# A change to a kernel

A Trainium2 kernel in Tile for eight cores. Each change is traced through the code before it is run; then its result is given, and at the end why.

## The inputs

From the reference program:

~~~python
kernel_name = 'mk_conv_seq_d2_conv_nchw256_492b0d'
~~~

The reference program's inputs, by name, type and shape, before any split over the cores:

~~~text
x: bfloat16 [16, 256, 32, 32]
L0_conv_w_qkv: bfloat16 [768, 256]
L0_conv_w_proj: bfloat16 [256, 256]
L0_conv_b_proj: bfloat16 [256]
L0_conv_g1: bfloat16 [256]
L0_conv_beta1: bfloat16 [256]
L0_conv_g2: bfloat16 [256]
L0_conv_beta2: bfloat16 [256]
L0_conv_w1: bfloat16 [1024, 256]
L0_conv_b1: bfloat16 [1024]
L0_conv_w2: bfloat16 [256, 1024]
L0_conv_b2: bfloat16 [256]
L1_conv_wf: bfloat16 [32, 256]
L1_conv_bf: bfloat16 [32]
L1_conv_wg: bfloat16 [32, 256]
L1_conv_bg: bfloat16 [32]
L1_conv_wh: bfloat16 [32, 256]
L1_conv_bh: bfloat16 [32]
L1_conv_wv: bfloat16 [256, 32]
L1_conv_bv: bfloat16 [256]
L1_conv_gamma: bfloat16 [1]
~~~

## The kernel

This version passes the check below. Lines that stand in the diff are not repeated here, as marked.

~~~python
from concourse import mybir
from concourse.masks import make_identity
from concourse.kernels.custom_comms.mesh import tile_mesh_allgather_device
F32 = mybir.dt.float32
F32R = mybir.dt.float32r
F16 = mybir.dt.float16
BF16 = mybir.dt.bfloat16
AF = mybir.ActivationFunctionType
OP = mybir.AluOpType
AX = mybir.AxisListType
SHIFT = 32.0
SCALE = 32.0 ** -0.5
def input_shard_spec():
    return {"x": (("core_a", "core_b", "hbm"), None, None, None)}
def kernel(tc, ins, outs):
    nc = tc.nc
    nc.scalar.preload_act_table_set("natural_log_exp_and_others")
    with (
        tc.sbuf_pool(name="const", bufs=1) as cp,
        tc.sbuf_pool(name="end", bufs=1) as ep,
        tc.psum_pool(name="ps", bufs=1) as pp,
    ):
        k = Kernel(tc, nc, ins, outs, cp, None, pp)
        k.ob = [ep.tile([128, 2, 1024], BF16, name="ob%d" % i) for i in range(2)]
        with tc.sbuf_pool(name="work", bufs=1) as k.wp:
            k.build()
        with tc.sbuf_pool(name="gat", bufs=1) as k.wp:
            k.gather()
def drain(g):
    for _ in g:
        pass
class Feed:
    def __init__(self, *gens):
        self.gens = list(gens)
    def step(self, n=1):
        for _ in range(n):
            while self.gens:
                try:
                    next(self.gens[0])
                    break
                except StopIteration:
                    self.gens.pop(0)
    def drain(self):
        while self.gens:
            self.step()
class Kernel:
    def __init__(self, tc, nc, ins, outs, cp, wp, pp):
        self.tc, self.nc, self.ins, self.out = tc, nc, ins, outs[0]
# ... lines 49 to 55 stand in the diff
        return self.wp.tile(shape, dt, name=tag, tag=tag, bufs=bufs)
    def ps_s(self):
# ... lines 58 to 67 stand in the diff
        drain(self.stats(0))
        self.wqkv([0, 2])
        drain(self.qk(0, 0))
# ... lines 71 to 85 stand in the diff
        self.wqkv([1, 3])
        yield
        yield from self.qk(0, 1)
    def rest1(self):
        self.vscale(1)
        for pr in range(3):
            yield from self.vproj(1, pr)
    def load(self):
        nc, ins, ct, wt = self.nc, self.ins, self.ct, self.wt
        na = wt("y", [128, 2048], BF16, 2)
        nc_ = wt("y", [128, 2048], BF16, 2)
        nb = wt("hr", [128, 4096], BF16, 1)
        def part(t, a, b, c):
            return t[:, a : a + b * c].rearrange("p (b c) -> p b c", b=b)
        self.wq_n = part(na, 0, 6, 256)
        self.wp_n = part(na, 1536, 2, 256)
        gb = part(nc_, 0, 4, 256)
        self.w1_n = part(nb, 0, 8, 256)
        self.w2_n = part(nb, 2048, 2, 1024)
        self.g1b, self.be1b, self.g2b, self.be2b = (gb[:, j, :] for j in range(4))
        self.x = [ct("x%d" % i, [128, 2, 1024], BF16) for i in range(2)]
        for k in range(2):
            nc.sync.dma_start(
                self.x[0][:, k, :], ins["x"][0, 128 * k : 128 * k + 128, :, :].rearrange("p a b -> p (a b)")
            )
        nc.scalar.dma_start(self.g1b, ins["L0_conv_g1"][:].partition_broadcast(128))
        for j in (0, 2, 4):
            nc.scalar.dma_start(
                self.wq_n[:, j : j + 2, :],
                ins["L0_conv_w_qkv"][128 * j : 128 * j + 256, :].rearrange("(j p) c -> p j c", p=128),
            )
        for t, n in ((self.be1b, "beta1"), (self.g2b, "g2"), (self.be2b, "beta2")):
            nc.sync.dma_start(t, ins["L0_conv_" + n][:].partition_broadcast(128))
        for k in range(2):
            nc.sync.dma_start(
                self.x[1][:, k, :], ins["x"][1, 128 * k : 128 * k + 128, :, :].rearrange("p a b -> p (a b)")
            )
        nc.sync.dma_start(self.wp_n, ins["L0_conv_w_proj"][:, :].rearrange("(j p) c -> p j c", p=128))
        nc.sync.dma_start(self.w1_n, ins["L0_conv_w1"][:, :].rearrange("(j p) c -> p j c", p=128))
        nc.sync.dma_start(self.w2_n, ins["L0_conv_w2"][:, :].rearrange("(j p) c -> p j c", p=128))
        self.wfgh_n = ct("wfgh_n", [32, 3, 256], BF16)
        for j, n in enumerate("fgh"):
            nc.sync.dma_start(self.wfgh_n[:, j, :], ins["L1_conv_w" + n][:, :])
        self.wv_n = ct("wv_n", [128, 2, 32], BF16)
        nc.sync.dma_start(self.wv_n[:], ins["L1_conv_wv"][:, :].rearrange("(j p) c -> p j c", p=128))
    def consts(self):
        nc, ct, ins = self.nc, self.ct, self.ins
        self.vinit()
        self.id32 = ct("id32", [128, 128], F32)
        make_identity(nc, self.id32[:])
        onesf = ct("onesf", [128, 128], F32)
        nc.vector.memset(onesf[:], 1.0 / 256.0)
        self.ones_b = ct("ones_b", [128, 128], BF16)
        nc.vector.tensor_copy(self.ones_b[:], onesf[:])
        self.ones_r = ct("ones_r", [128, 128], F32R)
        nc.vector.tensor_copy(self.ones_r[:], onesf[:])
        self.one1 = ct("one1", [128, 2], F32)
# ... lines 143 to 157 stand in the diff
        self.wqh = ct("wqh", [128, 2, 768], F16)
        self.wql = ct("wql", [128, 2, 768], F16)
        self.wmean = ct("wmean", [128, 6], F32)
    def wqkv(self, js):
        nc, wt = self.nc, self.wt
        for j in js:
            wg = wt("wg", [128, 256], F32, 2)
            m = self.wmean[:, j : j + 1]
            nc.vector.scalar_tensor_tensor(
                wg[:], self.wq_n[:, j, :], 1.0, self.g1b, op0=OP.mult, op1=OP.mult, accum_out=m
            )
            nc.vector.tensor_scalar(m, m, -1.0 / 256.0, None, op0=OP.mult)
            nc.vector.tensor_scalar(wg[:], wg[:], m, None, op0=OP.add)
            if j not in (2, 3):
                wb = wt("wb", [128, 256], F32, 1)
                nc.vector.scalar_tensor_tensor(
                    wb[:], self.wq_n[:, j, :], 1.0, self.be1b, op0=OP.mult, op1=OP.mult,
                    accum_out=self.bqkv[:, j : j + 1],
                )
            p = self.ps_f()
            for k in range(2):
                nc.tensor.transpose(p[:, 128 * k : 128 * k + 128], wg[:, 128 * k : 128 * k + 128], self.id32[:])
            pv = p[:, 0:256].rearrange("p (k c) -> p k c", k=2)
            cs = slice(128 * j, 128 * j + 128)
            nc.scalar.copy(self.wqh[:, :, cs], pv)
            nc.vector.tensor_tensor(self.wql[:, :, cs], pv, self.wqh[:, :, cs], op=OP.subtract)
    def prep2(self):
        nc, ct, wt = self.nc, self.ct, self.wt
        self.vf = ct("vf", [128, 32], F32)
        nc.vector.tensor_copy(self.vf[:], self.vecs[:])
        self.idb = ct("idb", [128, 128], BF16)
        nc.vector.tensor_copy(self.idb[:], self.id32[:])
        self.idr = ct("idr", [128, 128], F32R)
        nc.vector.tensor_copy(self.idr[:], self.id32[:])
        yield
        self.w1T = ct("w1T", [128, 2, 1024], F16)
        self.b1 = ct("b1", [128, 8], F32)
        m1 = ct("m1", [128, 8], F32)
        for j in range(8):
            wb = wt("wb", [128, 256], F32, 1)
            wg = wt("wg", [128, 256], F32, 2)
            nc.vector.scalar_tensor_tensor(
                wb[:], self.w1_n[:, j, :], 1.0, self.be2b, op0=OP.mult, op1=OP.mult, accum_out=self.b1[:, j : j + 1]
            )
            m = m1[:, j : j + 1]
            nc.vector.scalar_tensor_tensor(
                wg[:], self.w1_n[:, j, :], 1.0, self.g2b, op0=OP.mult, op1=OP.mult, accum_out=m
            )
            nc.vector.tensor_scalar(m, m, -1.0 / 256.0, None, op0=OP.mult)
            nc.vector.tensor_scalar(wg[:], wg[:], m, None, op0=OP.add)
            yield
            p = self.ps_f()
            for k in range(2):
                nc.tensor.transpose(p[:, 128 * k : 128 * k + 128], wg[:, 128 * k : 128 * k + 128], self.id32[:])
            nc.vector.tensor_copy(
                self.w1T[:, :, 128 * j : 128 * j + 128], p[:, 0:256].rearrange("p (k c) -> p k c", k=2)
            )
            yield
        nc.vector.tensor_tensor(self.b1[:], self.b1[:], self.vf[:, 2:10], op=OP.add)
        self.w2T = ct("w2T", [128, 8, 256], BF16)
        yield from self.trans_bf(self.w2_n, 2, 8, self.w2T)
        self.wpT = ct("wpT", [128, 2, 256], F32R)
        yield from self.trans_bf(self.wp_n, 2, 2, self.wpT)
        bv = ct("bv", [128, 2, 2], F32R)
        nc.vector.tensor_copy(bv[:], self.bqkv[:, 4:6].unsqueeze(2).to_broadcast([128, 2, 2]))
        self.bproj = ct("bproj", [128, 2], F32)
        for m in range(2):
            p = self.ps_f()
            for k in range(2):
# ... lines 227 to 233 stand in the diff
            for j in range(3):
                nc.tensor.transpose(
                    p[:, 96 * k + 32 * j : 96 * k + 32 * j + 32],
# ... lines 237 to 244 stand in the diff
        p = self.ps_f()
        for j in range(2):
            nc.tensor.transpose(p[0:32, 128 * j : 128 * j + 128], wvg[:, j, :], self.id32[:])
        self.wvT = ct("wvT", [32, 256], F32R)
        nc.vector.tensor_copy(self.wvT[:], p[0:32, 0:256])
        bh = ct("bh", [32, 2], F32R)
        nc.vector.tensor_copy(bh[:], self.vf[0:32, 16:17].to_broadcast([32, 2]))
        yield
        self.cb = ct("cb", [128, 2], F32)
        for m in range(2):
            p = self.ps_f()
            self.mm(p[:, 0:2], self.wvT[:, 128 * m : 128 * m + 128], bh[:])
            nc.vector.scalar_tensor_tensor(
                self.cb[:, m : m + 1], self.vf[:, 12 + m : 13 + m], self.vf[:, 17:18], p[:, 0:1],
                op0=OP.mult, op1=OP.add,
            )
            yield
    def trans_bf(self, src, nj, nk, dst):
        nc = self.nc
        for k0 in range(0, nk, 4):
            ks = min(4, nk - k0)
            p = self.ps_f(BF16)
            for k in range(ks):
                for j in range(nj):
                    c = 128 * (k * nj + j)
                    nc.tensor.transpose(
                        p[:, c : c + 128], src[:, j, 128 * (k0 + k) : 128 * (k0 + k) + 128], self.idb[:]
                    )
            nc.vector.tensor_copy(
                dst[:, k0 : k0 + ks, :], p[:, 0 : 128 * ks * nj].rearrange("p (k c) -> p k c", k=ks)
# ... lines 275 to 293 stand in the diff
        rs = self.rs[i] = wt("rstd", [128, 1024], F32, 2)
        for n in range(2):
            c = slice(512 * n, 512 * n + 512)
            sq = wt("sqh", [128, 2, 512], F32R, 1)
            for k in range(2):
                if i == 0:
# ... lines 300 to 306 stand in the diff
        x, rs = self.x[i], self.rs[i]
        qd, kd = [], []
        for a in range(2):
            qd.append(wt("qp", [128, 1024], F32R, 5))
            kd.append(wt("kp", [128, 1024], F32R, 5))
            self.q[i, 2 * g + a], self.k[i, 2 * g + a] = qd[a], kd[a]
        kk = wt("t4", [128, 1024], F32R, 4)
        hi = wt("t4", [128, 1024], F32R, 4)
        lo = wt("t4", [128, 1024], F32R, 4)
        t = wt("t4", [128, 1024], F32, 4)
        b = self.bqkv[:, g : g + 1]
        def spread(dst, row, src, eng):
            for a in range(2):
                for h in range(2):
                    p0 = 64 * a + 32 * h
# ... lines 322 to 343 stand in the diff
        for t in self.v:
            nc.gpsimd.memset(t[:].bitcast(F32), 0.0)
            nc.gpsimd.memset(t[:, :, 64:96].bitcast(F32), 1.0)
            nc.gpsimd.memset(t[:, :, 192:224].bitcast(F32), 1.0)
    def vscale(self, i):
        nc = self.nc
        rs = self.rs[i]
        pt = self.ps_f()
        for j in range(8):
            nc.tensor.matmul(
                pt[:, 2 * j : 2 * j + 2], rs[0:1, 128 * j : 128 * j + 128], self.one1[0:1, :], start=True, stop=True
            )
        self.rt = self.wt("rt", [128, 8, 2], F32, 1)
        nc.vector.tensor_copy(self.rt[:], pt[:, 0:16].rearrange("p (j c) -> p j c", j=8))
# ... lines 358 to 458 stand in the diff
        c = slice(512 * n, 512 * n + 512)
# ... lines 460 to 572 stand in the diff
        nc = self.nc
        ev = self.wt("ev", [128, 8, 2048], BF16, 1)
        for i in range(2):
            tile_mesh_allgather_device(
                self.tc, ev[:], self.ob[i][:].rearrange("p m n -> p (m n)"), "R p f -> S p R f",
                replica_groups=[list(range(8))],
            )
            for r in range(8):
                nc.sync.dma_start(
                    self.out[2 * r + i, :, :, :].rearrange("(m p) a b -> p m (a b)", p=128),
                    ev[:, r, :].rearrange("p (m n) -> p m n", m=2),
                )
~~~

## The check

Each version is built for the chip and then run in the instruction-level simulator with its race detector on. The run must end, and the outputs must be finite and agree with the reference within bounds. A version can fail by a data race, a semaphore race, a deadlock, NaN or inf, wrong values, a read of memory that it has not written, or a refusal by the build. The simulator fills memory that was never written with NaN and refuses most reads of bytes that still belong to an earlier tile. Tile gives a tile its slot at its first write; tiles of one tag take their slots in the order in which the code first writes them, while other ready work may be reordered; a deadlock over slots is found when the kernel is built.

## Change 1, to the kernel above

~~~diff
--- before.py
+++ after.py
@@ -49,7 +49,8 @@
         self.cp, self.wp, self.pp = cp, wp, pp
         self.q, self.k, self.rs = {}, {}, {}
         self.o, self.y, self.y2 = {}, {}, {}
-        self.fast_tail = False
+        self.fa, self.ga, self.hs = {}, {}, {}
+        self.units, self.wide = [], False
     def ct(self, name, shape, dt):
         return self.cp.tile(shape, dt, name=name)
     def wt(self, tag, shape, dt, bufs):
@@ -58,10 +59,22 @@
         return self.pp.tile([128, 1024], F32, name="s", tag="s", bufs=2)
     def ps_a(self):
         return self.pp.tile([128, 1024], F32, name="acc", tag="acc", bufs=1)
+    def pair(self):
+        if self.wide:
+            t = self.ps_s()
+            return t[:, 0:512], t[:, 512:1024]
+        return self.ps_f()[:], self.ps_f()[:]
     def ps_f(self, dt=F32):
         return self.pp.tile([128, 512 if dt == F32 else 1024], dt, name="f", tag="f", bufs=2)
     def mm(self, out, l, r, start=True, stop=True):
         self.nc.tensor.matmul(out, l, r, start=start, stop=stop)
+    def mm2(self, o0, o1, t0, t1, start=True, stop=True):
+        n = len(t0)
+        for ph, (a, b, ta, tb) in enumerate(((o0, o1, t0, t1), (o1, o0, t1, t0))):
+            for j in range(n):
+                first, last = ph == 0 and j == 0 and start, ph == 1 and j == n - 1 and stop
+                for out, (l, r), p in ((a, ta[j], 0), (b, tb[j], 64)):
+                    self.mm(out, l[p : p + 64], r[p : p + 64], first, last)
     def build(self):
         self.load()
         self.consts()
@@ -71,15 +84,27 @@
         self.wqkv([4, 5])
         self.vscale(0)
         drain(self.vproj(0, 0))
-        feed = Feed(self.rest0(), self.stats(1), self.qk(1, 0), self.prep2(), self.qk(1, 1), self.rest1())
-        feed2 = Feed(self.vproj(1, 3), self.ffn(0, 0), self.ffn(0, 1), self.l1(0))
-        feed3 = Feed(self.ffn(1, 0))
-        units = [(0, pr, qh) for pr in range(4) for qh in range(2)] + [(1, pr, qh) for qh in range(2) for pr in range(4)]
-        self.attention(units, feed, feed2, feed3)
-        feed3.drain()
-        self.fast_tail = True
-        drain(self.ffn(1, 1))
-        drain(self.l1(1))
+        f0 = Feed(self.rest0(), self.stats(1), self.qk(1, 0), self.prep2(), self.qk(1, 1), self.rest1())
+        f1 = Feed(self.vproj(1, 3), self.ffn(0, 0), self.ffn(0, 1), self.l1a(0))
+        f2 = Feed(self.l1c(0), self.ffn(1, 0))
+        with self.tc.manual_schedule(engines={mybir.EngineType.PE, mybir.EngineType.Activation}):
+            for pr in range(4):
+                self.group([(0, pr, 0), (0, pr, 1)])
+            self.group([(1, 0, 0), (1, 1, 0)])
+            self.group([(1, 2, 0), (1, 3, 0)])
+            self.group([(1, 0, 1), (1, 1, 1)])
+            self.group([(1, 2, 1), (1, 3, 1)])
+            n = len(self.units)
+            self.l1units(0, n - 16)
+            self.run({0: (f0, 1), 60: (f0, 99), 64: (f1, 2), n - 18: (f1, 99), n - 6: (f2, 2)})
+            f2.drain()
+            self.wide = True
+            drain(self.ffn(1, 1))
+            drain(self.l1a(1))
+            self.units = []
+            self.l1units(1, 0)
+            self.run({})
+            drain(self.l1c(1))
     def rest0(self):
         for pr in range(1, 4):
             yield from self.vproj(0, pr)
@@ -143,15 +168,17 @@
         nc.vector.memset(self.one1[:], 1.0)
         self.vecs = ct("vecs", [128, 32], BF16)
         v = self.vecs
-        nc.vector.memset(v[:], 0.0)
-        def col(c, n, k, p=128):
-            nc.gpsimd.dma_start(v[0:p, c : c + k], ins[n][:].rearrange("(j p) -> p j", p=p))
+        nc.gpsimd.memset(v[:], 0.0)
+        def col(c, n, k, p=128, p0=0):
+            nc.gpsimd.dma_start(v[p0 : p0 + p, c : c + k], ins[n][:].rearrange("(j p) -> p j", p=p))
         col(0, "L0_conv_b_proj", 2)
         col(2, "L0_conv_b1", 8)
         col(10, "L0_conv_b2", 2)
         col(12, "L1_conv_bv", 2)
-        col(14, "L1_conv_bf", 1, 32)
-        col(15, "L1_conv_bg", 1, 32)
+        for p0 in (0, 64):
+            nc.gpsimd.memset(v[p0 + 32 : p0 + 64, 15:16], 1.0)
+            col(14, "L1_conv_bf", 1, 32, p0)
+            col(15, "L1_conv_bg", 1, 32, p0)
         col(16, "L1_conv_bh", 1, 32)
         nc.gpsimd.dma_start(v[:, 17:18], ins["L1_conv_gamma"][:].partition_broadcast(128))
         self.bqkv = ct("bqkv", [128, 6], F32)
@@ -227,7 +254,8 @@
                 self.mm(p[:, 0:2], self.wpT[:, k, 128 * m : 128 * m + 128], bv[:, k, :], k == 0, k == 1)
             nc.vector.tensor_tensor(self.bproj[:, m : m + 1], p[:, 0:1], self.vf[:, m : m + 1], op=OP.add)
             yield
-        self.wfg = ct("wfg", [128, 2, 96], F32R)
+        self.wfg = ct("wfg", [128, 2, 2, 128], F32R)
+        nc.gpsimd.memset(self.wfg[:].bitcast(F32), 0.0)
         self.wh = ct("wh", [128, 2, 32], BF16)
         p = self.ps_f(BF16)
         for k in range(2):
@@ -237,8 +265,10 @@
                     self.wfgh_n[:, j, 128 * k : 128 * k + 128],
                     self.idb[0:32, 0:32],
                 )
-        nc.vector.tensor_copy(self.wfg[:], p[:, 0:192].rearrange("p (k c) -> p k c", k=2))
-        nc.vector.tensor_copy(self.wh[:], self.wfg[:, :, 64:96].bitcast(F32))
+        pv = p[:, 0:192].rearrange("p (k j c) -> p k j c", k=2, j=3)
+        for c in (0, 64):
+            nc.vector.tensor_copy(self.wfg[:, :, :, c : c + 32], pv[:, :, 0:2, :])
+        nc.vector.tensor_copy(self.wh[:], pv[:, :, 2, :])
         yield
         wvg = ct("wvg", [128, 2, 32], F32)
         nc.vector.tensor_scalar(wvg[:], self.wv_n[:], self.vf[:, 17:18], None, op0=OP.mult)
@@ -275,19 +305,19 @@
             )
             yield
     def rstd(self, xr, sq, r):
-        nc, wt = self.nc, self.wt
-        t = wt("lnt", [128, 512], F32, 2)
-        pm = self.ps_f()
-        for k in range(2):
-            self.mm(pm[:], self.ones_b[:], xr[:, k, :], k == 0, k == 1)
-        nc.scalar.activation(t[:], pm[:], AF.Square)
-        pv = self.ps_f()
-        for k in range(2):
-            self.mm(pv[:], self.ones_r[:], sq[:, k, :], k == 0, k == 1)
-        nc.vector.tensor_tensor(t[:], pv[:], t[:], op=OP.subtract)
+        nc = self.nc
+        t = self.wt("lnt", [128, 512], F32, 1)
+        pm, pv = self.pair()
+        self.mm2(
+            pm, pv, [(self.ones_b[:], xr[:, k, :]) for k in range(2)], [(self.ones_r[:], sq[:, k, :]) for k in range(2)]
+        )
+        yield
+        nc.scalar.activation(t[:], pm, AF.Square)
+        nc.vector.tensor_tensor(t[:], pv, t[:], op=OP.subtract)
         nc.vector.tensor_scalar(t[:], t[:], 0.0, 1e-5, op0=OP.max, op1=OP.add)
+        yield
         nc.scalar.activation(t[:], t[:], AF.Ln)
-        nc.scalar.activation(r[:], t[:], AF.Exp, scale=-0.5)
+        nc.scalar.activation(r, t[:], AF.Exp, scale=-0.5)
     def stats(self, i):
         nc, wt = self.nc, self.wt
         x = self.x[i]
@@ -300,7 +330,7 @@
                     nc.scalar.activation(sq[:, k, :], x[:, k, c], AF.Square)
                 else:
                     nc.gpsimd.tensor_tensor(sq[:, k, :], x[:, k, c], x[:, k, c], op=OP.mult)
-            self.rstd(x[:, :, c], sq, rs[:, c])
+            yield from self.rstd(x[:, :, c], sq, rs[:, c])
             yield
     def qk(self, i, g):
         nc, wt = self.nc, self.wt
@@ -322,22 +352,24 @@
                     eng.dma_start(
                         dst[a][64 * h + row : 64 * h + row + 32, :].bitcast(F32), src[p0 : p0 + 32, :].bitcast(F32)
                     )
+        p = self.proj_x(x, 256 + 128 * g)
+        yield
         for n in range(2):
             c = slice(512 * n, 512 * n + 512)
-            p = self.proj_x(x, 256 + 128 * g, n)
-            nc.vector.tensor_tensor(kk[:, c], p[:], rs[:, c], op=OP.mult)
-            yield
+            nc.vector.tensor_tensor(kk[:, c], p[n], rs[:, c], op=OP.mult)
         spread(kd, 0, kk, nc.sync)
         spread(kd, 32, kk, nc.gpsimd)
+        yield
+        p = self.proj_x(x, 128 * g)
+        yield
         for n in range(2):
             c = slice(512 * n, 512 * n + 512)
-            p = self.proj_x(x, 128 * g, n)
-            nc.vector.tensor_tensor(t[:, c], p[:], rs[:, c], op=OP.mult)
+            nc.vector.tensor_tensor(t[:, c], p[n], rs[:, c], op=OP.mult)
             nc.vector.tensor_scalar(hi[:, c], t[:, c], b, None, op0=OP.add)
             nc.vector.scalar_tensor_tensor(lo[:, c], t[:, c], b, hi[:, c].bitcast(F32), op0=OP.add, op1=OP.subtract)
-            yield
         spread(qd, 0, hi, nc.sync)
         spread(qd, 32, lo, nc.gpsimd)
+        yield
     def vinit(self):
         nc = self.nc
         self.v = [self.ct("v%d" % p, [128, 8, 224], F32R) for p in range(4)]
@@ -358,101 +390,145 @@
     def vproj(self, i, pr):
         nc = self.nc
         x = self.x[i]
-        p = self.ps_f()
-        for j in range(8):
-            n = 0
-            for w in (self.wqh, self.wql):
+        p = self.pair()
+        for j in range(4):
+            t = [
+                [
+                    (x[:, k, 512 * n + 128 * j : 512 * n + 128 * j + 128], w[:, k, 512 + 64 * pr : 576 + 64 * pr])
+                    for w in (self.wqh, self.wql) for k in range(2)
+                ]
+                for n in range(2)
+            ]
+            self.mm2(p[0][:, 64 * j : 64 * j + 64], p[1][:, 64 * j : 64 * j + 64], t[0], t[1])
+        yield
+        for n in range(2):
+            pv = p[n][:, 0:256].rearrange("p (j h c) -> p j h c", j=4, h=2)
+            for h in range(2):
+                nc.vector.tensor_tensor(
+                    self.v[pr][:, 4 * n : 4 * n + 4, 128 * h : 128 * h + 32], pv[:, :, h, :],
+                    self.rt[:, 4 * n : 4 * n + 4, 0:1].to_broadcast([128, 4, 32]), op=OP.mult,
+                )
+        yield
+    def proj_x(self, x, c0):
+        p = self.pair()
+        t = [
+            [(w[:, k, c0 : c0 + 128], x[:, k, 512 * n : 512 * n + 512]) for w in (self.wqh, self.wql) for k in range(2)]
+            for n in range(2)
+        ]
+        self.mm2(p[0], p[1], t[0], t[1])
+        return p
+    def group(self, subs):
+        g = {"subs": subs}
+        for kt in range(8):
+            for b in range(2):
+                self.units.append((g, kt, b))
+    def l1units(self, i, at):
+        g = {"l1": i}
+        self.units[at:at] = [(g, kt, None) for kt in range(8)]
+    def scores(self, u):
+        g, kt, b = u
+        t = self.ps_s()
+        ks = slice(128 * kt, 128 * kt + 128)
+        for h in range(2):
+            if b is None:
+                fa, ga = self.fa[g["l1"]], self.ga[g["l1"]]
+                l, r = ga[64 * h : 64 * h + 34, ks], fa[64 * h : 64 * h + 34, 512 * h : 512 * h + 512]
+            else:
+                i, pr, qh = g["subs"][b]
+                l = self.k[i, pr][64 * h : 64 * h + 64, ks]
+                r = self.q[i, pr][64 * h : 64 * h + 64, 512 * qh : 512 * qh + 512]
+            self.mm(t[:, 512 * h : 512 * h + 512], l, r)
+        return t
+    def av(self, g, kt, ps):
+        if kt == 0:
+            if "l1" in g:
+                self.l1acc = g["acc"] = [self.ps_f(), self.ps_f()]
+            else:
+                g["acc"] = self.ps_a()
+        if "l1" in g:
+            a = [t[0:64, :] for t in g["acc"]]
+            hs = self.hs[g["l1"]]
+            t = [(hs[:, kt, :], ps[0][:, 512 * n : 512 * n + 512]) for n in range(2)]
+            self.mm2(a[0], a[1], [t[0]], [t[1]], kt == 0, kt == 7)
+            return
+        a = [g["acc"][:, 512 * n : 512 * n + 512] for n in range(2)]
+        t = []
+        for b in range(2):
+            v = self.v[g["subs"][b][1]]
+            t.append([(v[:, kt, 96 * h : 96 * h + 128], ps[b][:, 512 * h : 512 * h + 512]) for h in range(2)])
+        for ph in range(2):
+            for h in range(2):
+                for b, p in ((ph, 0), (1 - ph, 64)):
+                    l, r = t[b][h]
+                    self.mm(
+                        a[b], l[p : p + 64], r[p : p + 64],
+                        kt == 0 and ph == 0 and h == 0, kt == 7 and ph == 1 and h == 1,
+                    )
+            if ph == 0:
+                yield
+        if kt == 7:
+            self.later += [self.finish(g)]
+    def av_pieces(self, u, ps):
+        r = self.av(u[0], u[1], ps)
+        return r
+    def run(self, feeds):
+        nc, units = self.nc, self.units
+        self.later = []
+        s = {0: self.scores(units[0])}
+        p, work, feed = {}, [], (None, 0)
+        for n, u in enumerate(units):
+            feed = feeds.get(n, feed)
+            if feed[1] == 99:
+                feed[0].drain()
+                feed = (None, 0)
+            if n + 1 < len(units):
+                s[n + 1] = self.scores(units[n + 1])
+            self.pieces(work, 1)
+            l1 = u[2] is None
+            p[n] = self.wt("p", [128, 1024], F32R, 5)
+            if l1:
+                nc.scalar.activation(p[n][:], s.pop(n)[:], AF.Exp)
+                work.append((n, self.av(u[0], u[1], [p.pop(n)]), 1))
+            else:
+                nc.scalar.activation(p[n][:], s.pop(n)[:], AF.Exp, bias=-SHIFT, scale=SCALE)
+                if u[2] == 1:
+                    work.append((n, self.av(u[0], u[1], [p.pop(n - 1), p.pop(n)]), 2))
+            for g in list(self.later):
+                if next(g, 1):
+                    self.later.remove(g)
+            if feed[0] is not None:
+                feed[0].step(feed[1])
+        while work:
+            self.pieces(work, 1)
+        for g in self.later:
+            drain(g)
+    def pieces(self, work, k):
+        if not work:
+            return
+        n, gen, left = work[0]
+        if next(gen, 1):
+            work.pop(0)
+    def finish(self, g):
+        nc, wt = self.nc, self.wt
+        acc = g["acc"]
+        for i, pr, qh in g["subs"]:
+            if (i, 0) not in self.o:
                 for k in range(2):
-                    self.mm(
-                        p[:, 64 * j : 64 * j + 64], x[:, k, 128 * j : 128 * j + 128],
-                        w[:, k, 512 + 64 * pr : 576 + 64 * pr], n == 0, n == 3,
-                    )
-                    n += 1
-            if j == 3:
-                yield
-        pv = p[:].rearrange("p (j h c) -> p j h c", j=8, h=2)
-        for h in range(2):
-            nc.vector.tensor_tensor(
-                self.v[pr][:, :, 128 * h : 128 * h + 32], pv[:, :, h, :],
-                self.rt[:, :, 0:1].to_broadcast([128, 8, 32]), op=OP.mult,
-            )
-        yield
-    def proj_x(self, x, c0, n):
-        p = self.ps_f()
-        c = 0
-        for w in (self.wqh, self.wql):
-            for k in range(2):
-                self.mm(p[:], w[:, k, c0 : c0 + 128], x[:, k, 512 * n : 512 * n + 512], c == 0, c == 3)
-                c += 1
-        return p
-    def attention(self, groups, feed, feed2, feed3):
-        nc, wt = self.nc, self.wt
-        units = [(g, kt) for g in groups for kt in range(8)]
-        s, p, acc = {}, {}, {}
-        def scores(n):
-            (i, pr, qh), kt = units[n]
-            t = s[n] = self.ps_s()
-            for h in range(2):
-                b = 64 * h
-                self.mm(
-                    t[:, 512 * h : 512 * h + 512],
-                    self.k[i, pr][b : b + 64, 128 * kt : 128 * kt + 128],
-                    self.q[i, pr][b : b + 64, 512 * qh : 512 * qh + 512],
-                )
-        def av(n):
-            g, kt = units[n]
-            i, pr, qh = g
-            if kt == 0:
-                acc[g] = self.ps_a()
-            a = acc[g]
-            for h in range(2):
-                for r in range(2):
-                    self.mm(
-                        a[:, 512 * r : 512 * r + 512],
-                        self.v[pr][64 * r : 64 * r + 64, kt, 96 * h : 96 * h + 128],
-                        p[n][64 * r : 64 * r + 64, 512 * h : 512 * h + 512],
-                        kt == 0 and h == 0, kt == 7 and h == 1,
-                    )
-            if kt == 7:
-                self.finish(g, a)
-        scores(0)
-        for n in range(len(units)):
-            if n + 1 < len(units):
-                i1 = units[n + 1][0][0]
-                if i1 == 1 and units[n][0][0] == 0:
-                    feed.drain()
-                scores(n + 1)
-            if n:
-                av(n - 1)
-            p[n] = wt("p", [128, 1024], F32R, 3)
-            nc.scalar.activation(p[n][:], s[n][:], AF.Exp, bias=-SHIFT, scale=SCALE)
-            i = units[n][0][0]
-            if i == 0:
-                feed.step()
-            else:
-                if n > 66:
-                    feed2.step()
-                if n == 96:
-                    feed2.drain()
-                if n > 98:
-                    feed3.step()
-        av(len(units) - 1)
-    def finish(self, g, acc):
-        nc, wt = self.nc, self.wt
-        i, pr, qh = g
-        if (i, 0) not in self.o:
-            for k in range(2):
-                self.o[i, k] = wt("ot", [128, 1024], F32R, 2)
-        t = wt("at", [128, 512], F32, 2)
-        nc.vector.tensor_copy(t[:], acc[:, 0:512])
-        nc.vector.tensor_tensor(t[:], acc[:, 512:1024], t[:], op=OP.add)
-        rl = wt("rl", [128, 512], F32, 2)
+                    self.o[i, k] = wt("ot", [128, 1024], F32R, 2)
+        t = wt("at", [128, 1024], F32, 1)
+        for b in range(2):
+            nc.vector.tensor_copy(t[:, 512 * b : 512 * b + 512], acc[:, 512 * b : 512 * b + 512])
+        nc.vector.tensor_scalar(t[64:128, :], t[64:128, :], 2.0**-62, 2.0**62, op0=OP.max, op1=OP.min)
+        yield
+        yield
+        rl = wt("rl", [128, 1024], F32, 1)
         nc.scalar.activation(rl[64:128, :], t[64:128, :], AF.Ln)
         nc.scalar.activation(rl[0:64, :], rl[64:128, :], AF.Exp, scale=-1.0)
-        b = 64 * (pr % 2)
-        nc.vector.tensor_tensor(
-            self.o[i, pr // 2][b : b + 64, 512 * qh : 512 * qh + 512], t[0:64, :], rl[0:64, :], op=OP.mult
-        )
+        for b, (i, pr, qh) in enumerate(g["subs"]):
+            cs, r0 = slice(512 * b, 512 * b + 512), 64 * (pr % 2)
+            nc.vector.tensor_tensor(
+                self.o[i, pr // 2][r0 : r0 + 64, 512 * qh : 512 * qh + 512], t[0:64, cs], rl[0:64, cs], op=OP.mult
+            )
     def ffn(self, i, n):
         nc, wt = self.nc, self.wt
         x = self.x[i]
@@ -460,113 +536,122 @@
         if n == 0:
             self.y2[i] = wt("y2", [128, 2, 1024], F32R, 1)
         y = wt("y", [128, 2, 512], F32, 2)
-        yr = wt("yr", [128, 2, 512], BF16, 1)
+        yr = wt("yb", [128, 2, 512], BF16, 1)
         sq = wt("sqh", [128, 2, 512], F32R, 1)
+        p = self.pair()
+        t = [[(self.wpT[:, k, 128 * m : 128 * m + 128], self.o[i, k][:, c]) for k in range(2)] for m in range(2)]
+        self.mm2(p[0], p[1], t[0], t[1])
+        yield
         for m in range(2):
-            p = self.ps_f()
-            for k in range(2):
-                self.mm(p[:], self.wpT[:, k, 128 * m : 128 * m + 128], self.o[i, k][:, c], k == 0, k == 1)
             nc.vector.scalar_tensor_tensor(
-                y[:, m, :], p[:], self.bproj[:, m : m + 1], x[:, m, c], op0=OP.add, op1=OP.add
-            )
-            nc.gpsimd.tensor_copy(yr[:, m, :], y[:, m, :])
+                y[:, m, :], p[m], self.bproj[:, m : m + 1], x[:, m, c], op0=OP.add, op1=OP.add
+            )
+            (nc.vector if self.wide else nc.gpsimd).tensor_copy(yr[:, m, :], y[:, m, :])
+        yield
+        for m in range(2):
             nc.scalar.activation(sq[:, m, :], y[:, m, :], AF.Square)
-            yield
+        yield
         rs = wt("rstdh", [128, 512], F32, 1)
-        self.rstd(yr, sq, rs)
-        yh = wt("yh", [128, 2, 512], F16, 1)
+        yield from self.rstd(yr, sq, rs[:])
+        yh = wt("yb", [128, 2, 512], F16, 1)
         for m in range(2):
             nc.vector.tensor_tensor(yh[:, m, :], y[:, m, :], rs[:], op=OP.mult)
         yield
         hr = wt("hr", [128, 8, 512], F16, 1)
-        for f in range(8):
-            p = self.ps_f()
-            for k in range(2):
-                self.mm(p[:], self.w1T[:, k, 128 * f : 128 * f + 128], yh[:, k, :], k == 0, k == 1)
-            if f % 2:
-                nc.scalar.activation(hr[:, f, :], p[:], AF.Relu, bias=self.b1[:, f : f + 1])
-            else:
-                nc.vector.tensor_scalar(hr[:, f, :], p[:], self.b1[:, f : f + 1], 0.0, op0=OP.add, op1=OP.max)
-            yield
+        for f in range(0, 8, 2):
+            p = self.pair()
+            t = [[(self.w1T[:, k, 128 * (f + e) : 128 * (f + e) + 128], yh[:, k, :]) for k in range(2)] for e in range(2)]
+            self.mm2(p[0], p[1], t[0], t[1])
+            yield
+            nc.scalar.activation(hr[:, f, :], p[0], AF.Relu, bias=self.b1[:, f : f + 1])
+            nc.vector.tensor_scalar(hr[:, f + 1, :], p[1], self.b1[:, f + 1 : f + 2], 0.0, op0=OP.add, op1=OP.max)
+        yield
         y2 = self.y2[i]
+        p = self.pair()
+        for f in range(0, 8, 2):
+            t = [[(self.w2T[:, f + e, 128 * m : 128 * m + 128], hr[:, f + e, :]) for e in range(2)] for m in range(2)]
+            self.mm2(p[0], p[1], t[0], t[1], f == 0, f == 6)
+            yield
         for m in range(2):
-            p = self.ps_f()
-            for f in range(8):
-                self.mm(p[:], self.w2T[:, f, 128 * m : 128 * m + 128], hr[:, f, :], f == 0, f == 7)
-                if f in (1, 3, 5):
-                    yield
             nc.vector.scalar_tensor_tensor(
-                y2[:, m, c], p[:], self.vf[:, 10 + m : 11 + m], y[:, m, :], op0=OP.add, op1=OP.add
-            )
-            yield
-    def ps_l(self):
-        if self.fast_tail:
-            return self.pp.tile([128, 512], F32, name="s", tag="s", bufs=2)
-        return self.ps_f()
-    def l1(self, i):
+                y2[:, m, c], p[m], self.vf[:, 10 + m : 11 + m], y[:, m, :], op0=OP.add, op1=OP.add
+            )
+        yield
+    def l1a(self, i):
         nc, wt = self.nc, self.wt
         y2 = self.y2[i]
         y2b = wt("hr", [128, 2, 1024], BF16, 1)
-        nc.gpsimd.tensor_copy(y2b[:], y2[:].bitcast(F32))
-        fa = wt("t4", [34, 1024], F32R, 4)
-        ga = wt("t4", [34, 1024], F32R, 4)
-        nc.gpsimd.memset(ga[32:34, :].bitcast(F32), 1.0)
-        for n in range(2):
-            c = slice(512 * n, 512 * n + 512)
-            for j, d in ((0, fa), (1, ga)):
-                p = self.ps_l()
-                for k in range(2):
-                    self.mm(p[0:32, :], self.wfg[:, k, 32 * j : 32 * j + 32], y2[:, k, c], k == 0, k == 1)
-                nc.vector.tensor_scalar(d[0:32, c], p[0:32, :], self.vf[0:32, 14 + j : 15 + j], None, op0=OP.add)
-            yield
+        for m in range(2):
+            (nc.vector if self.wide else nc.gpsimd).tensor_copy(y2b[:, m, :], y2[:, m, :].bitcast(F32))
+        fa = self.fa[i] = wt("t4", [128, 1024], F32R, 4)
+        ga = self.ga[i] = wt("t4", [128, 1024], F32R, 4)
+        for j, d in ((0, fa), (1, ga)):
+            p = self.pair()
+            t = [[(self.wfg[:, k, j, :], y2[:, k, 512 * n : 512 * n + 512]) for k in range(2)] for n in range(2)]
+            self.mm2(p[0], p[1], t[0], t[1])
+            yield
+            for n in range(2):
+                nc.vector.tensor_scalar(
+                    d[:, 512 * n : 512 * n + 512], p[n], self.vf[:, 14 + j : 15 + j], None, op0=OP.add
+                )
+        hs = self.hs[i] = wt("hs", [128, 8, 64], F32R, 1)
+        nc.gpsimd.memset(hs[:, :, 32:64].bitcast(F32), 1.0)
+        yield
         mx = wt("mx", [128, 8, 2], F32, 1)
         for j in range(8):
-            for n in range(2):
-                p = self.ps_l()
-                self.mm(p[:], fa[0:32, 128 * j : 128 * j + 128], ga[0:32, 512 * n : 512 * n + 512])
-                nc.vector.reduce_max(mx[:, j, n : n + 1], p[:], axis=AX.X)
-            yield
-        hs = wt("hs", [128, 8, 64], F32R, 1)
-        nc.gpsimd.memset(hs[:, :, 32:64].bitcast(F32), 1.0)
-        p = self.ps_f()
-        for j in range(8):
-            for k in range(2):
-                self.mm(p[:, 32 * j : 32 * j + 32], y2b[:, k, 128 * j : 128 * j + 128], self.wh[:, k, :], k == 0, k == 1)
-        nc.vector.tensor_copy(hs[:, :, 0:32], p[:, 0:256].rearrange("p (j c) -> p j c", j=8))
-        yield
+            p = self.pair()
+            for h in range(2):
+                r = slice(64 * h, 64 * h + 32)
+                self.mm(p[h], fa[r, 128 * j : 128 * j + 128], ga[r, 512 * h : 512 * h + 512])
+            yield
+            for h in range(2):
+                nc.vector.reduce_max(mx[:, j, h : h + 1], p[h], axis=AX.X)
+        p = self.pair()
+        for j in range(4):
+            t = [[(y2b[:, k, 512 * n + 128 * j : 512 * n + 128 * j + 128], self.wh[:, k, :]) for k in range(2)] for n in range(2)]
+            self.mm2(p[0][:, 32 * j : 32 * j + 32], p[1][:, 32 * j : 32 * j + 32], t[0], t[1])
+        yield
+        for n in range(2):
+            nc.vector.tensor_copy(hs[:, 4 * n : 4 * n + 4, 0:32], p[n][:, 0:128].rearrange("p (j c) -> p j c", j=4))
         mhl = wt("mhl", [128, 8, 2], F32R, 1)
         nc.vector.tensor_tensor(mx[:, :, 0], mx[:, :, 0], mx[:, :, 1], op=OP.max)
         nc.vector.tensor_scalar(mhl[:, :, 0], mx[:, :, 0], -1.0, None, op0=OP.mult)
         nc.vector.scalar_tensor_tensor(
             mhl[:, :, 1], mx[:, :, 0], -1.0, mhl[:, :, 0].bitcast(F32), op0=OP.mult, op1=OP.subtract
         )
-        for n in range(2):
-            p = self.ps_l()
-            for j in range(4):
-                self.mm(p[0:2, 128 * j : 128 * j + 128], mhl[:, 4 * n + j, :], self.idr[:])
-            nc.vector.tensor_copy(fa[32:34, 512 * n : 512 * n + 512], p[0:2, :])
-        yield
+        yield
+        p = self.pair()
+        for j in range(4):
+            c = slice(128 * j, 128 * j + 128)
+            self.mm2(p[0][0:2, c], p[1][0:2, c], [(mhl[:, j, :], self.idr[:])], [(mhl[:, 4 + j, :], self.idr[:])])
+        yield
+        for n in range(2):
+            c = slice(512 * n, 512 * n + 512)
+            nc.vector.tensor_copy(fa[32:34, c], p[n][0:2, :])
+            nc.vector.tensor_copy(fa[96:98, c], p[n][0:2, :])
+        yield
+    def l1c(self, i):
+        nc, wt = self.nc, self.wt
+        y2 = self.y2[i]
+        acc = self.l1acc
         rl = wt("t4", [64, 1024], F32, 4)
         xn = wt("t4", [32, 1024], F32R, 4)
         for n in range(2):
             c = slice(512 * n, 512 * n + 512)
-            acc = self.ps_f()
-            for kt in range(8):
-                s = self.ps_l()
-                self.mm(s[:], ga[:, 128 * kt : 128 * kt + 128], fa[:, c])
-                pt = wt("p1", [128, 512], F32R, 2)
-                nc.scalar.activation(pt[:], s[:], AF.Exp)
+            nc.scalar.activation(rl[32:64, c], acc[n][32:64, :], AF.Ln)
+            nc.scalar.activation(rl[0:32, c], rl[32:64, c], AF.Exp, scale=-1.0)
+            nc.vector.tensor_tensor(xn[:, c], acc[n][0:32, :], rl[0:32, c], op=OP.mult)
+            if not self.wide:
                 yield
-                self.mm(acc[0:64, :], hs[:, kt, :], pt[:], kt == 0, kt == 7)
-            nc.scalar.activation(rl[32:64, c], acc[32:64, :], AF.Ln)
-            nc.scalar.activation(rl[0:32, c], rl[32:64, c], AF.Exp, scale=-1.0)
-            nc.vector.tensor_tensor(xn[:, c], acc[0:32, :], rl[0:32, c], op=OP.mult)
-            yield
+        for n in range(2):
+            c = slice(512 * n, 512 * n + 512)
+            p = self.pair()
             for m in range(2):
-                p = self.ps_l()
-                self.mm(p[:], self.wvT[:, 128 * m : 128 * m + 128], xn[:, c])
+                self.mm(p[m], self.wvT[:, 128 * m : 128 * m + 128], xn[:, c])
+            yield
+            for m in range(2):
                 nc.vector.scalar_tensor_tensor(
-                    self.ob[i][:, m, c], p[:], self.cb[:, m : m + 1], y2[:, m, c].bitcast(F32), op0=OP.add, op1=OP.add
+                    self.ob[i][:, m, c], p[m], self.cb[:, m : m + 1], y2[:, m, c].bitcast(F32), op0=OP.add, op1=OP.add
                 )
             yield
     def gather(self):
~~~

### Trace

1. Diff hunks in order.
- `__init__` adds `fa, ga, hs`, `units`, `wide`. `pair` gives two `f` slots, or the halves of one `s` tile. `mm2` splits the contraction into rows 0-63 and 64-127.
- `build` replaces `attention` with `group`, `l1units` and `run`, under a manual order of PE and ACT.
- `consts` writes `vecs` columns 14 and 15 at partitions 0 and 64, and column 15 also at 32 and 96.
- `wfg` grows to [128,2,2,128]; `wh` is read from PSUM.
- `rstd`, `stats`, `qk`, `vproj` and `proj_x` use `pair` and yield at new points.
- `run` is new, `av` and `finish` are rewritten; `p` has 5 slots, while `at` and `rl` have 1 slot of 4 KiB.
- `ffn`, `l1a` and `l1c` are split by yields; tag `yb` is shared by `yr` and `yh`; `p1` is gone.

2. PSUM space: `s` takes 2 x 2 banks, `acc` takes 2 and `f` takes 2, so 8 banks in all. This fits. SBUF growth is small: `p` +8 KiB, `lnt` -2, `yr`/`yh` to `yb` -2, `p1` -4, `wfg` +1.25, about +1.25 KiB net. The total is not formed here.

3. Constants. Do rows 32-33 and 96-97 of `ga` hold 1.0? `nc.gpsimd.memset(v[p0 + 32 : p0 + 64, 15:16], 1.0)` sets the bias for both halves. `wfg` is zeroed outside columns 0-31 and 64-95, so those rows get 0 + 1. `fa` rows 32 and 96 are overwritten by the copies from `p[n][0:2, :]`. Closed.

4. `mm2` order for n=2: o0@row 0, o1@row 64, o0@0, o1@64, then o1@0, o0@64, o1@0, o0@64. At the swap, o1@64 is followed directly by o1@0, so two row tiles write one bank. The Trainium skill, PSUM page, says different row tiles may not access one bank at once, and that such writes raise the collision error. Tile leaves TensorE pairs to queue order. The old `av` gave each bank one row tile. This is a real hazard on the chip. Whether the simulator overlaps row tiles is not shown, so it stays possible.

5. `run` timing. Each trip emits `scores(n+1)`, one piece, the exponential, the `later` entries, then the feed. The av of a pair is appended at the end of an odd n and takes two trips: phase 0 at n+1, phase 1 at n+2. At n=1 the kt=0 pair is appended; its pieces run at n=2 and n=3. The same parity holds throughout the first 64 units. The pair (62, 63), which is kt=7 of group (0,3), is appended at n=63. Its phase 0 runs at n=64 and its phase 1 at n=65.

6. Feed f0, one step a trip: rest0 has 6+1+4=11 yields, stats(1) 6, qk(1,0) 4, prep2 26, qk(1,1) 4, for 51 in all. rest1 starts at step 52, which is n=51. Is `v[2]` of image 0 still needed then? Its last av, units 46/47, ended at n=49, so no. `qp` slots: q[1,2] and q[1,3] take the slots of q[0,1] and q[0,2], whose scores were emitted by n=46, while qk(1,1) starts at n=47. Closed.

7. Feed f1 begins at n=64 with two steps. Step 1 emits the matmuls of `vproj(1, 3)`. Step 2 writes `self.v[pr][:, 4 * n : 4 * n + 4, ...]` for both n, kt=7 included. Phase 1 of group (0,3), kt=7, is emitted at n=65 and reads `l[p : p + 64]` from that same `v[3]`. In program order it reads image 1's values. Dependencies follow program order, so this is wrong on every schedule: 64 of 1024 keys in each query half use the wrong V. The old code held this feed until `n > 66`.

8. The next f1 step is more direct. At n=65, `pieces` ends av(63) and does `self.later += [self.finish(g)]`. The `later` loop in the same trip advances `finish` to its first `yield`, after the copies into `t`. At n=66 it reaches the second `yield`. Only at n=67 does it run `self.o[i, pr // 2][r0 : r0 + 64, 512 * qh : 512 * qh + 512]` with i=0, pr=3, r0=64, for qh 0 and 1.

9. What does f1 do at n=65? Its third step finds `vproj` exhausted, and `Feed.step` pops it and enters `ffn(0, 0)`. Before its first yield that emits `self.mm2(p[0], p[1], t[0], t[1])` with operands `self.o[i, k][:, c]`, c = 0:512. For k=1 and p=64 the moving operand is `o[0,1]` rows 64-127, columns 0-511. These are among the bytes that group (0,3) writes at n=67.

10. Could anyone have written those rows earlier? Writers of `o[0,1]` are `finish` for pr=2 (rows 0-63) and pr=3 (rows 64-127). Allocation `wt("ot", ...)` writes nothing and no memset covers it. The `ot` slots are on their first tiles. The Python object exists, so tracing does not stop on a missing key. The read is recorded before any write of those bytes, and no dependency can make it wait for a later-traced write. PE is also held in program order. So the matmul reads never-written bytes, which the simulator holds as NaN. No printed line orders it otherwise.

11. Slots for image 1: `o[1,*]` needs `ot` slots released by `ffn(0,1)`, which starts at f1 step 19, n=73. The first `finish` of image 1 writes near n=83. No cycle there.

12. L1 units: n=128 before insertion, so they sit at 112-119. f1 drains at n=110, before `scores(112)` at n=111. The two `f` slots held as `l1acc` are free of other users until f2 starts at n=122. av of unit 119 runs at n=121, before `l1c(0)` reads. Closed.

13. Weighing: the read of `o[0,1]` rows 64-127 at n=65, two trips before their writer, is certain on every schedule. The stale `v[3]` use is also certain but gives finite errors. The row-tile bank clash comes earlier in time, but is only possible in the simulator. The forecast is a failure by a read of never-written memory, with NaN as its visible trace if the read itself is not refused.

Verdict before the run: it reads memory that it has not written, or goes out of bounds (chance of passing: 5 in 100).

### Result

The version failed with a data race.

~~~text
concourse.bass_interp.WorkerRaceCondition: Worker process crashed during simulation: 1 (exit code 1), 2 (exit code 1), 3 (exit code 1), 4 (exit code 1), 5 (exit code 1), 6 (exit code 1), 7 (exit code 1), 8 (exit code 1)
Worker 1 raised bass_rust.PsumBankConflict: PSUM bank conflict (core 0): PE WRITE(f_186) and the earlier PE WRITE(f_186) both use PSUM bank 0, partitions 0-31, and nothing orders them: the earlier instruction is PE instruction #4 and engine PE is only synchronized with PE instructions through #0. PSUM collision: two Tensor Engine matmuls from different row tiles (stationary operands at SBUF partitions 0 and 64, tiling mode 64x128) write the same PSUM bank quadrant (partitions 0-127 and 0-127) without ordering. The PE array runs different row tiles of one tiling mode concurrently; on trn2 this  [cut]
Prior Instruction I-190 :  PE Matmult wait:S[DMAHW1_88]>=16 out=[dt.float32@f_186_set:[[512, 128], [1, 512]]] in=[dt.bfloat16@x0_112_set+1024:[[2048, 64], [1, 512]], dt.bfloat16@ones_b_157_set:[[128, 64], [1, 128]]] start_tensor_calc=False stop_tensor_calc=False tile_size=(64, 128) tile_position=(0, 0) ldweights=False  layer=timed_kernel
Current Instruction I-193 :  PE Matmult out=[dt.float32@f_186_set:[[512, 128], [1, 512]]] in=[dt.bfloat16@x0_112_set+131072:[[2048, 64], [1, 512]], dt.bfloat16@ones_b_157_set+8192:[[128, 64], [1, 128]]] start_tensor_calc=False stop_tensor_calc=False tile_size=(64, 128) tile_position=(64, 0) ldweights=False  layer=timed_kernel
Prior Instruction Traceback:
File "kernel.py", line 26, in kernel
k.build()
File "kernel.py", line 81, in build
drain(self.stats(0))
File "kernel.py", line 30, in drain
for _ in g:
File "kernel.py", line 333, in stats
yield from self.rstd(x[:, :, 
~~~

## Trying a fix

Step 4 found it: I-190 accumulates `x0` partitions 0-63 into `f_186`, I-193 partitions 64-127, unordered in `mm2`. The repair needs one row tile per bank, in `av` too: contract 128 rows. Steps 7 to 10 require starting `f1` at 67, after `finish`.

~~~diff
--- before.py
+++ after.py
@@ -71,9 +71,7 @@
     def mm2(self, o0, o1, t0, t1, start=True, stop=True):
         n = len(t0)
-        for ph, (a, b, ta, tb) in enumerate(((o0, o1, t0, t1), (o1, o0, t1, t0))):
-            for j in range(n):
-                first, last = ph == 0 and j == 0 and start, ph == 1 and j == n - 1 and stop
-                for out, (l, r), p in ((a, ta[j], 0), (b, tb[j], 64)):
-                    self.mm(out, l[p : p + 64], r[p : p + 64], first, last)
+        for out, t in ((o0, t0), (o1, t1)):
+            for j, (l, r) in enumerate(t):
+                self.mm(out, l, r, j == 0 and start, j == n - 1 and stop)
     def build(self):
         self.load()
@@ -97,5 +95,5 @@
             n = len(self.units)
             self.l1units(0, n - 16)
-            self.run({0: (f0, 1), 60: (f0, 99), 64: (f1, 2), n - 18: (f1, 99), n - 6: (f2, 2)})
+            self.run({0: (f0, 1), 60: (f0, 99), 67: (f1, 2), n - 18: (f1, 99), n - 6: (f2, 2)})
             f2.drain()
             self.wide = True
@@ -457,13 +455,9 @@
             v = self.v[g["subs"][b][1]]
             t.append([(v[:, kt, 96 * h : 96 * h + 128], ps[b][:, 512 * h : 512 * h + 512]) for h in range(2)])
-        for ph in range(2):
+        for b in range(2):
             for h in range(2):
-                for b, p in ((ph, 0), (1 - ph, 64)):
-                    l, r = t[b][h]
-                    self.mm(
-                        a[b], l[p : p + 64], r[p : p + 64],
-                        kt == 0 and ph == 0 and h == 0, kt == 7 and ph == 1 and h == 1,
-                    )
-            if ph == 0:
+                l, r = t[b][h]
+                self.mm(a[b], l, r, kt == 0 and h == 0, kt == 7 and h == 1)
+            if b == 0:
                 yield
         if kt == 7:
~~~

Every `mm2` and `av` product now spans 128 rows, so no bank is accumulated by two row tiles. At 67 `finish` has written `o[0, 1]` before the feed runs, and `v[3]` is no longer read. `f1` needs 49 steps, about 25 trips, and its second `ffn` reads `o` at 76, before image 1 allocates at 81. No space is added. The main risk is an SBUF total. Chance of passing: 77 in 100.

The patched version passed the check.

The run confirms that the patched version builds and passes, and no chip ran it. Full-row contraction cures the clash but gives up the paired 64-row tiles in `mm2` and `av`. "The repair needs one row tile per bank" is too strong, since ordering the row tiles' writes would also do. "require starting `f1` at 67" is false: from 66, `ffn(0, 0)` would start at 67, after `finish`. No run tested that hunk alone.

## Why change 1 failed

The deciding rule is on the Trainium skill's PSUM page and in the message: different row tiles may not write one bank at once, and software must separate them. Before the change, `rstd` contracted all 128 rows at once, and the old `av` gave each bank one row tile. A chip would be harmed: the skill gives error 1004 as measured from 4 fp32 columns up, and here there are 512.

The trace in hindsight. Step 4 reached the hazard and named the rule, then closed with "Whether the simulator overlaps row tiles is not shown, so it stays possible". The rule gives queue order no standing across row tiles, and `self.mm(out, l[p : p + 64], r[p : p + 64], first, last)` has nothing that orders them. Step 4 also looked only at the swap of `o1`; the reported pair is on `o0`.

Step 13 granted that the clash comes earlier in time, but it kept that doubt and ranked the clash below the read. `mm2` is first reached at `drain(self.stats(0))`, before any unit is run.

The second fault of steps 7 to 10 survives a recount: `finish` writes `o[0,1]` at n=67, while `ffn(0, 0)` reads it at n=65. The patched version starts that feed at 67, which puts the write of `v[3]` at 67 and `ffn(0, 0)` at n=68, so it lacks the fault. What the second fault does by itself was not seen, because the failing run stopped earlier.

To carry over. When matmuls of different row tiles of one tiling mode write the same 32-partition quadrant of one PSUM bank, look for a drain or other completion order between writes from different row tiles; TensorE queue order does not supply it on trn2.
